# A change to a kernel

A Trainium2 kernel in raw Bass. Each change is traced through the code before it is run; then its result is given, and at the end why.

## The inputs

From the reference program:

~~~python
kernel_name = 'mk_seq_postln_d1_jaxref_r8_83b021'
~~~

The reference program's inputs, by name, type and shape:

~~~text
L0_attn_embeddings: float32 [8, 512, 128]
L0_attn_W_Q: float32 [128, 128]
L0_attn_W_K: float32 [128, 128]
L0_attn_W_V: float32 [128, 128]
L0_ffn_gate_w: float32 [128, 8]
L0_ffn_gate_b: float32 [8]
L0_ffn_w1: float32 [8, 128, 512]
L0_ffn_b1: float32 [8, 512]
L0_ffn_w2: float32 [8, 512, 128]
L0_ffn_b2: float32 [8, 128]
L0_ffn_ln_g: float32 [128]
L0_ffn_ln_b: float32 [128]
~~~

## The kernel

This version passes the check below. Parts that the changes do not touch are left out, as marked.

~~~python
from contextlib import ExitStack
import concourse.bass as bass
from concourse import mybir
F32 = mybir.dt.float32
F16 = mybir.dt.float16
BF16 = mybir.dt.bfloat16
I32 = mybir.dt.int32
U32 = mybir.dt.uint32
U8 = mybir.dt.uint8
ALU = mybir.AluOpType
ACT = mybir.ActivationFunctionType
AX = mybir.AxisListType
P = 128
GROUPS = (3, 5)
UNROLL = 8
LAG = 2
TEMPERATURE = 0.9
EPS = 1e-5
WSCALE = 64.0
MASKED = -1e30
RSQRT_MAGIC = float(0x5F3759DF)
def moe_block(nc, emb, W_Q, W_K, W_V, gate_w, gate_b, w1, b1, w2, b2, ln_g, ln_b, out):
    B, S, D = emb.shape
    E, _, F = w1.shape
    TB = S // P
    NT = B * TB
    N = NT * P
    FC = F // P
    TOPK = 2
    SCALE = float(D) ** -0.5
# ... lines 31 to 37 left out
    J = sum(group_tiles)
    PREFILL = J // B
    assert J % B == 0
    ROW = D + 2
    GATE, BACK = D, D + 1
    slots = nc.dram_tensor("slots", [J * P, ROW], F32, kind="Internal").ap()
    returned = nc.dram_tensor("returned", [TOPK * N + J * P, D], F32, kind="Internal").ap()
    ctx = ExitStack()
    with ctx:
        def sb(name, shape, dt=F32):
            return ctx.enter_context(nc.sbuf_tensor(name, shape, dt))
        def sem(name):
            return ctx.enter_context(nc.semaphore(name))
# ... lines 51 to 54 left out
        before = sb("before", [P, P], F16)
# ... lines 56 to 68 left out
        OFF = [P * i * (i + 1) // 2 for i in range(TB + 1)]
        probs = sb("probs", [P, OFF[TB]])
        probsT = sb("probsT", [P, OFF[TB]])
        negmax = sb("negmax", [P, NT])
        rowsum = sb("rowsum", [P, NT])
        rinv = sb("rinv", [P, TB])
        z = sb("z", [P, TB, D])
        stats = sb("stats", [P, TB, 6])
        moments = sb("moments", [P, TB, 2])
        rstd = sb("rstd", [P, TB])
        var, square = sb("var", [P, TB]), sb("square", [P, TB])
        xn = sb("xn", [P, TB, D])
        xnT = sb("xnT", [P, S])
        x1 = sb("x1", [P, NT, D])
        gw = sb("gw", [P, E])
        gb = sb("gb", [P, E])
        lng = sb("lng", [P, D])
        lnb = sb("lnb", [P, D])
        logits = sb("logits", [P, TB, E])
# ... lines 88 to 93 left out
        NG = max(GROUPS) * TB * TOPK
        total = sb("total", [P, NG, E])
        running = sb("running", [P, NG, E])
        place = sb("place", [P, NG, E])
# ... lines 98 to 103 left out
        HB = 4
# ... lines 105 to 107 left out
        rows = sb("rows", [P, TOPK, NT, ROW])
        W = 2 * F
        wf = sb("wf", [P, W])
        PART = 2 * W + P
        experts = sb("experts", [P, E * PART], F16)
        BW, LO = F + D, 32
        bias_f = sb("bias_f", [LO + E, BW])
        bias_t = sb("bias_t", [LO + E, BW], F16)
        bias = sb("bias", [P, BW], F16)
# ... lines 117 to 124 left out
        SETS = [(0, group_b0[1] * TB, 0), (group_b0[1] * TB, mid, 1), (mid, NT, 1)]
# ... lines 126 to 130 left out
        bank = [ctx.enter_context(nc.psum_tensor(f"bank{i}", [P, 512], F32)) for i in range(8)]
        A0, A1, S01, S2, S3, T0, T1, O = bank
# ... lines 133 to 141 left out
        ew_loaded = sem("ew_loaded")
        prefilled = sem("prefilled")
        wT_psum, wT_ready = sem("wT_psum"), sem("wT_ready")
        m_psum, m_ready = sem("m_psum"), sem("m_ready")
        xT_psum, xT_ready = sem("xT_psum"), sem("xT_ready")
        g_psum, g_ready = sem("g_psum"), sem("g_ready")
        v_psum, v_ready = sem("v_psum"), sem("v_ready")
        scores_psum, negmax_ready = sem("scores_psum"), sem("negmax_ready")
        probs_ready = sem("probs_ready")
        pT_psum, pT_act, pT_dve = sem("pT_psum"), sem("pT_act"), sem("pT_dve")
        attn_psum, attn_read = sem("attn_psum"), sem("attn_read")
        dve_step = sem("dve_step")
        xn_ready, xnT_psum, xnT_ready = sem("xn_ready"), sem("xnT_psum"), sem("xnT_ready")
        halves_ready, x1_kept = sem("halves_ready"), sem("x1_kept")
        x1b_ready = sem("x1b_ready")
        rows_copied = [sem(f"rows_copied{g}") for g in range(len(GROUPS))]
        logits_psum, logits_read = sem("logits_psum"), sem("logits_read")
        chosen_ready = sem("chosen_ready")
        route_psum, route_read = sem("route_psum"), sem("route_read")
        egap_ready = sem("egap_ready")
        dispatch_ready = sem("dispatch_ready")
        dispatched = [sem(f"dispatched{g}") for g in range(len(GROUPS))]
        ws_ready = sem("ws_ready")
# ... lines 165 to 175 left out
        moments_ready, normed = sem("moments_ready"), sem("normed")
        scaled, summed = sem("scaled"), sem("summed")
        res_ready, stored = sem("res_ready"), sem("stored")
        NCONST = 14
        UNITS = 3
        UNIT = [(0, 1), (2,), (3,)]
        block = ctx.enter_context(nc.Block())
        emb_t = emb.rearrange("b (t p) d -> b p t d", p=P)
        out_t = out.rearrange("b (t p) d -> b p t d", p=P)
        def chunks(e, low):
            return experts[:, bass.ds(e * PART, 2 * W)].rearrange("p (c k d) -> p c k d", k=2, d=P)[:, :, low, :]
        @block.sync
        def _(sp):
            def batch(x, b):
                return x[b] if isinstance(b, int) else x[bass.ds(b, 1)].rearrange("a p t d -> (a p) t d")
            def copies(b, group):
                tiles = bass.ds(b * TB, TB)
                sp.wait_ge(xn_ready, b + 1)
                sp.dma_start(x1[:, tiles, :], xn[:]).then_inc(x1_kept, 16)
                sp.wait_ge(halves_ready, b + 1)
                sp.dma_start(rows[:, 1, tiles, 0:D], rows[:, 0, tiles, 0:D]).then_inc(rows_copied[group], 16)
            def load_x_in(b):
                sp.wait_ge(xT_psum, b)
                sp.dma_start(x_in[:], batch(emb_t, b)).then_inc(x_in_loaded, 16)
            def load_x_res(b):
                sp.wait_ge(attn_read, b)
                sp.dma_start(x_res[:], batch(emb_t, b)).then_inc(x_res_loaded, 16)
            def beside_step(b, group):
                load_x_in(b + 2)
                copies(b - 1, group)
                load_x_res(b + 1)
# ... lines 207 to 228 left out
            for g in range(len(GROUPS)):
                sp.wait_ge(dispatched[g], 16 * TOPK * GROUPS[g] * TB)
                i0, i1 = group_first[g] // UNROLL, (group_first[g] + group_tiles[g]) // UNROLL
                def slot_loads(i, first=False):
                    if not first:
                        sp.wait_ge(meta_loaded, 16 * i)
# ... lines 235 to 238 left out
                    for s in range(UNROLL):
# ... lines 240 to 242 left out
                        elif s >= HB:
                            sp.wait_ge(slotT_psum, s - HB + 1)
                        sp.dma_start(slot_x[:, s % HB, :], slots[bass.ds(first_slot + s * P, P), 0:D]).then_inc(slot_loaded[s % HB], 16)
                if i0 == 0:
                    slot_loads(0, first=True)
# ... lines 248 to 264 left out
        def _(pe):
            def transpose_x(b):
                pe.wait_ge(x_in_loaded, (b + 1) * 16)
                if not isinstance(b, int) or b:
                    pe.wait_ge(v_ready, b)
                for t in range(TB):
                    m = nc.tensor.transpose(A0[:, t * P:(t + 1) * P], x_in[:, t, :], ident[:])
                m.then_inc(xT_psum, 1)
            def project_g(b):
                pe.wait_ge(xT_ready, b + 1)
                nc.tensor.matmul(A0[:], mqk[:], xT[:], start=True, stop=True).then_inc(g_psum, 1)
            def project_v(b):
                pe.wait_ge(g_ready, b + 1)
                for t in range(TB):
                    m = nc.tensor.matmul(A0[:, t * P:(t + 1) * P], xT[:, t * P:(t + 1) * P], wv[:], start=True, stop=True)
                m.then_inc(v_psum, 1)
            def scores(b):
                pe.wait_ge(g_ready, b + 1)
                if not isinstance(b, int) or b:
                    pe.wait_ge(probs_ready, b * UNITS)
                for u in range(UNITS):
                    for i in UNIT[u]:
                        nc.tensor.matmul(score[i], gT[:, i * P:(i + 1) * P], xT[:, 0:(i + 1) * P], start=True, stop=False)
                        m = nc.tensor.matmul(score[i][:, i * P:(i + 1) * P], ident_b[:], mask[:], start=False, stop=True)
                    m.then_inc(scores_psum, 1)
            def transpose_probs(b, u):
                bk = (T0, T1, T0)[u]
                pe.wait_ge(probs_ready, b * UNITS + (u + 1))
                if u == 2:
                    pe.wait_ge(pT_act, b * 2 + 1)
                elif u == 0:
                    if not isinstance(b, int) or b:
                        pe.wait_ge(pT_act, b * 2)
                elif not isinstance(b, int) or b:
                    pe.wait_ge(pT_dve, b)
                o0 = OFF[UNIT[u][0]]
                for i in UNIT[u]:
                    for j in range(i + 1):
                        o = OFF[i] + j * P
                        m = nc.tensor.transpose(bk[:, o - o0:o - o0 + P], probs[:, o:o + P], ident[:])
                m.then_inc(pT_psum, 1)
            def weigh_values(b, u):
                if u == 1:
                    pe.wait_ge(pT_dve, b + 1)
                else:
                    pe.wait_ge(pT_act, b * 2 + (1 if u == 0 else 2))
                if u == 0:
                    pe.wait_ge(v_ready, b + 1)
                    if not isinstance(b, int) or b:
                        pe.wait_ge(attn_read, b)
                for i in UNIT[u]:
                    for j in range(i + 1):
                        o = OFF[i] + j * P
                        m = nc.tensor.matmul(O[:, i * P:(i + 1) * P], probsT[:, o:o + P], v[:, j, :],
                                             start=(j == 0), stop=(j == i))
                if u == UNITS - 1:
                    m.then_inc(attn_psum, 1)
            def transpose_xn(b):
                pe.wait_ge(xn_ready, b + 1)
                if not isinstance(b, int) or b:
                    pe.wait_ge(logits_read, b)
                for t in range(TB):
                    m = nc.tensor.transpose(A1[:, t * P:(t + 1) * P], xn[:, t, :], ident[:])
                m.then_inc(xnT_psum, 1)
            def gate(b):
                pe.wait_ge(xnT_ready, b + 1)
                for t in range(TB):
                    m = nc.tensor.matmul(A1[:, t * E:(t + 1) * E], xnT[:, t * P:(t + 1) * P], gw[:], start=True, stop=True)
                m.then_inc(logits_psum, 1)
            def step(b, first=False, last=False, routed=False):
                if not last:
                    transpose_x(b + 1)
                transpose_probs(b, 0)
                if routed:
                    pe.wait_ge(route_read, 1)
                transpose_probs(b, 1)
                if not last:
                    project_g(b + 1)
                weigh_values(b, 0)
                transpose_probs(b, 2)
                weigh_values(b, 1)
                if not first:
                    transpose_xn(b - 1)
                weigh_values(b, 2)
                if not first:
                    gate(b - 1)
                if not last:
                    project_v(b + 1)
                    scores(b + 1)
            def prefix_sums(g):
                last_b = group_b0[g] + GROUPS[g]
                pe.wait_ge(chosen_ready, last_b)
                pe.wait_ge(pT_dve, min(last_b + 2, B))
                t0, n = group_b0[g] * TB, GROUPS[g] * TB
                picked = chosen[:, :, t0:t0 + n, :].rearrange("p k t e -> p k (t e)")
                w = TOPK * n * E
                halves = (T1, O)
                if g:
                    pe.wait_ge(attn_read, last_b)
                else:
                    pe.wait_ge(attn_read, last_b + 2)
                nc.tensor.matmul(halves[0][:, 0:w].rearrange("p (k c) -> p k c", k=TOPK), before[:], picked, start=True, stop=True)
                nc.tensor.matmul(halves[1][:, 0:w].rearrange("p (k c) -> p k c", k=TOPK), ones_h[:], picked, start=True, stop=True).then_inc(route_psum, 1)
            pe.wait_ge(const_ready, NCONST)
            pe.wait_ge(w_loaded, 48)
# ... lines 370 to 379 left out
            ROUTE_AT = group_b0[1] + 2
# ... lines 381 to 392 left out
            pe.wait_ge(bias_ready, 5)
            pe.wait_ge(dispatch_ready, 2)
            pe.wait_ge(logits_read, B)
            def transpose_slots(i, s):
                pe.wait_ge(slot_loaded[s % HB], i * (UNROLL // HB * 16) + (s // HB + 1) * 16)
                src = slot_x[:, s % HB, :].bitcast(F16)
                dst = psT[s % 2][:, 0:P].bitcast(F16)
                for k in range(2):
                    m = nc.tensor.transpose(dst[:, k * P:(k + 1) * P], src[:, k * D:(k + 1) * D], ident_h[:])
                m.then_inc(slotT_psum, 1)
            def of_expert(col, n, offset):
                return experts[:].bitcast(U8)[:, 2 * col:][:, bass.ds(offset, 2 * n)].bitcast(F16)
            def expand(i, s, e):
                pe.wait_ge(slotT_ready, i * UNROLL + (s + 1))
                xh, xl = slot_xT[:, s % 2, 0:P], slot_xT[:, s % 2, P:2 * P]
                picked = of_expert(2 * W, P, e)
                for c in range(FC):
                    o = psH[s % 2][:, c * P:(c + 1) * P]
                    high, low = of_expert(2 * c * P, P, e), of_expert((2 * c + 1) * P, P, e)
                    nc.tensor.matmul(o, high, xh, start=True, stop=False)
                    nc.tensor.matmul(o, high, xl, start=False, stop=False)
                    nc.tensor.matmul(o, low, xh, start=False, stop=False)
                    m = nc.tensor.matmul(o, bias[:, c * P:(c + 1) * P], picked, start=False, stop=True)
                m.then_inc(h_psum, 1)
            def contract(j, s, e):
                pe.wait_ge(h_split, j + 1)
                both, main = psY[s % HB][:, 0:2 * D], psY[s % HB][:, 0:D]
                for c in range(FC):
                    col, rows_c = 2 * (F + c * D), slice(c * P, (c + 1) * P)
                    if c == FC - 1:
                        nc.tensor.matmul(main, of_expert(2 * W, P, e), bias[:, F:BW], start=False, stop=False)
                        nc.tensor.matmul(main, hl[:, s % HB, rows_c], of_expert(col, D, e), start=False, stop=False)
                    m = nc.tensor.matmul(both, hh[:, s % HB, rows_c], of_expert(col, 2 * D, e), start=(c == 0), stop=(c == FC - 1))
                    if c < FC - 1:
                        nc.tensor.matmul(main, hl[:, s % HB, rows_c], of_expert(col, D, e), start=False, stop=False)
                m.then_inc(y_psum, 1)
            def expert_numbers(first, n):
                _, e = nc.values_load_multi_w_load_instructions(expert_of[0:1, bass.ds(first, n)],
                                                                engines=[mybir.EngineType.PE], min_val=0, max_val=E - 1,
                                                                skip_runtime_bounds_check_because="assign() computes 0 .. E - 1")
                return [pe.snap(x * (2 * PART)) for x in e]
            def body(i, last=False):
                e = expert_numbers(i * UNROLL, UNROLL + LAG)
                for s in range(UNROLL):
                    if s < UNROLL - 1:
                        transpose_slots(i, s + 1)
                    elif not last:
                        transpose_slots(i + 1, 0)
                    if not isinstance(i, int) or i or s >= LAG:
                        contract(i * UNROLL + s - LAG, (s - LAG) % UNROLL, e[s])
                    expand(i, s, e[s + LAG])
# ... lines 444 to 452 left out
        def _(act):
            def copy_g(b):
                act.wait_ge(g_psum, b + 1)
                nc.scalar.activation(gT[:], A0[:], ACT.Copy).then_inc(g_ready, 1)
            def copy_v(b):
                act.wait_ge(v_psum, b + 1)
                nc.scalar.activation(v[:].rearrange("p t d -> p (t d)"), A0[:], ACT.Copy).then_inc(v_ready, 1)
            def copy_xnT(b):
                act.wait_ge(xnT_psum, b + 1)
                nc.scalar.activation(xnT[:], A1[:], ACT.Copy).then_inc(xnT_ready, 1)
            def copy_probsT(b, u):
                act.wait_ge(pT_psum, b * UNITS + (u + 1))
                a, n = OFF[UNIT[u][0]], OFF[UNIT[u][-1] + 1] - OFF[UNIT[u][0]]
                nc.scalar.activation(probsT[:, a:a + n], T0[:, 0:n], ACT.Copy).then_inc(pT_act, 1)
            def exponentials(b):
                for u in range(UNITS):
                    act.wait_ge(negmax_ready, b * UNITS + (u + 1))
                    for i in UNIT[u]:
                        col = bass.ds(b * TB + i, 1)
                        m = nc.scalar.activation(probs[:, OFF[i]:OFF[i + 1]], score[i], ACT.Exp,
                                                 bias=negmax[:, col], accum_out=rowsum[:, col])
                    m.then_inc(probs_ready, 1)
            def copy_xT(b):
                act.wait_ge(xT_psum, b + 1)
                nc.scalar.activation(xT[:], A0[:], ACT.Copy).then_inc(xT_ready, 1)
            def load_expert(e):
                if not isinstance(e, int) or e:
                    act.wait_ge(wl_ready, e)
                act.dma_start(wf[:, 0:F], w1[bass.ds(e, 1)].rearrange("a p f -> (a p) f")).then_inc(ew_loaded, 16)
                act.dma_start(wf[:, F:W].rearrange("p (c d) -> p c d", c=FC),
                             w2[bass.ds(e, 1)].rearrange("a (c p) d -> p (a c) d", p=P)).then_inc(ew_loaded, 16)
            def prefill(b):
                act.dma_start(slots[bass.ds(b * (PREFILL * P), PREFILL * P), :].rearrange("(j p) w -> p j w", p=P),
                             y[:, bass.ds(b * PREFILL, PREFILL), :]).then_inc(prefilled, 16)
            def weights_high(e):
                act.wait_ge(ws_ready, e + 1)
                nc.scalar.activation(chunks(e, 0), wf[:].rearrange("p (c d) -> p c d", d=P), ACT.Copy).then_inc(wh_ready, 1)
            def step(b, first=False, last=False):
                if not last:
                    copy_xT(b + 1)
                copy_probsT(b, 0)
                if not last:
                    copy_g(b + 1)
                if not first:
                    load_expert(b)
                prefill(b)
                copy_probsT(b, 2)
                if not first:
                    copy_xnT(b - 1)
                if not last:
                    copy_v(b + 1)
                    exponentials(b + 1)
                weights_high(b)
            def gate_exp(g):
                t0, n = group_b0[g] * TB, GROUPS[g] * TB
                act.wait_ge(chosen_ready, group_b0[g] + GROUPS[g])
                nc.scalar.activation(egap[:, t0:t0 + n], gap[:, t0:t0 + n], ACT.Exp,
                                     scale=1.0 / TEMPERATURE).then_inc(egap_ready, 1)
            load_expert(0)
            act.wait_ge(const_ready, NCONST)
            act.wait_ge(wT_psum, 1)
            nc.scalar.activation(wqkT[:], A1[:, 0:2 * P], ACT.Copy).then_inc(wT_ready, 1)
            act.wait_ge(m_psum, 1)
            nc.scalar.activation(mqk[:], A1[:, 2 * P:3 * P], ACT.Copy, scale=SCALE).then_inc(m_ready, 1)
            copy_xT(0)
            copy_g(0)
            copy_v(0)
            exponentials(0)
            step(0, first=True)
            ROUTE_AT = group_b0[1] + 2
            with act.Fori(1, ROUTE_AT) as b:
                step(b)
            gate_exp(0)
            with act.Fori(ROUTE_AT, B - 1) as b:
                step(b)
            step(B - 1, last=True)
            copy_xnT(B - 1)
            gate_exp(1)
            def copy_slots(j, s):
                act.wait_ge(slotT_psum, j + 1)
                nc.scalar.activation(slot_xT[:, s % 2, :], psT[s % 2][:, 0:P].bitcast(F16), ACT.Copy).then_inc(slotT_ready, 1)
            def gelu(j, s):
                act.wait_ge(h_psum, j + 1)
                nc.scalar.activation(h[:, s % 2, :], psH[s % 2][:], ACT.Gelu, scale=1.0 / WSCALE).then_inc(gelu_ready, 1)
            def weigh_low(j, s):
                nc.scalar.activation(y_low[:, s % HB, :], psY[s % HB][:, D:2 * D], ACT.Copy,
                                     scale=slot_meta[:, bass.ds(j, 1), 0:1].rearrange("p a d -> p (a d)")).then_inc(y_low_ready, 1)
            def body(i, last=False):
                act.wait_ge(meta_loaded, (i + 1) * 16)
                for s in range(UNROLL):
                    if s < UNROLL - 1 or not last:
                        copy_slots(i * UNROLL + (s + 1), s + 1)
                    gelu(i * UNROLL + s, s)
                    if not isinstance(i, int) or i or s >= LAG:
                        weigh_low(i * UNROLL + (s - LAG), (s - LAG) % UNROLL)
# ... lines 548 to 552 left out
            for s in range(LAG):
                act.wait_ge(y_psum, J - LAG + s + 1)
                weigh_low(J - LAG + s, (J - LAG + s) % UNROLL)
            def normalise(i, second):
                t0, t1, g = SETS[i]
                act.wait_ge(moments_ready, len(SETS) * second + i + 1)
                for u0, u1 in ((t0, (t0 + t1) // 2), ((t0 + t1) // 2, t1)):
                    for t in range(u0, u1):
                        m = nc.scalar.activation(pair[second][:, t, :], pair[0][:, t, :], ACT.Identity,
                                                 bias=sum_shift[:, t:t + 1], scale=sum_rstd[:, t:t + 1])
                    m.then_inc(res_ready if second else normed, 1)
            for second in (0, 1):
                for i in range(len(SETS)):
                    normalise(i, second)
        @block.vector
        def _(dve):
            chain = [0]
            def link(ins):
                chain[0] += 1
                ins.then_inc(dve_step, 1)
                dve.wait_ge(dve_step, chain[0])
            def maxima(b):
                for u in range(UNITS):
                    dve.wait_ge(scores_psum, b * UNITS + (u + 1))
                    for i in UNIT[u]:
                        m = nc.vector.reduce_max(negmax[:, bass.ds(b * TB + i, 1)], score[i], AX.X, negate=True)
                    m.then_inc(negmax_ready, 1)
            def copy_probsT(b):
                dve.wait_ge(pT_psum, b * UNITS + 2)
                a, n = OFF[2], OFF[3] - OFF[2]
                nc.vector.tensor_copy(probsT[:, a:a + n], T1[:, 0:n]).then_inc(pT_dve, 1)
            def residual(b):
                dve.wait_ge(attn_psum, b + 1)
                nc.vector.reciprocal(rinv[:], rowsum[:, bass.ds(b * TB, TB)])
                dve.drain()
                dve.wait_ge(x_res_loaded, (b + 1) * 16)
                for t in range(TB):
                    m = nc.vector.scalar_tensor_tensor(out=z[:, t, :], in0=O[:, t * P:(t + 1) * P], scalar=rinv[:, t:t + 1],
                                                       in1=x_res[:, t, :], op0=ALU.mult, op1=ALU.add)
                m.then_inc(attn_read, 1)
            def rsqrt_step(i, r, variance, tmp):
                v = nc.vector
                if i == 0:
                    v.tensor_scalar(r.bitcast(I32), variance.bitcast(I32), -0.5, RSQRT_MAGIC, ALU.mult, ALU.add)
                elif i in (1, 5):
                    v.tensor_tensor(tmp, r, r, ALU.mult)
                elif i == 2:
                    v.tensor_tensor(tmp, tmp, variance, ALU.mult)
                elif i == 3:
                    v.scalar_tensor_tensor(out=tmp, in0=tmp, scalar=-10.0 / 3.0, in1=tmp, op0=ALU.add, op1=ALU.mult)
                elif i == 4:
                    v.scalar_tensor_tensor(out=r, in0=tmp, scalar=5.0, in1=r, op0=ALU.add, op1=ALU.mult)
                elif i == 6:
                    v.scalar_tensor_tensor(out=tmp, in0=tmp, scalar=-0.5 * 0.375 ** 3, in1=variance, op0=ALU.mult, op1=ALU.mult)
                else:
                    v.scalar_tensor_tensor(out=r, in0=tmp, scalar=1.5 * 0.375, in1=r, op0=ALU.add, op1=ALU.mult)
            def norm_and_choose(b, norm=True, choose=True):
                v = nc.vector
                c = b - 1
                tiles, ctiles = (bass.ds(x * TB, TB) for x in (b, c))
                if norm:
                    dve.wait_ge(attn_read, b + 1)
                    for t in range(TB):
                        v.bn_stats(stats[:, t, :], z[:, t, :])
                if choose:
                    dve.wait_ge(logits_psum, b)
                    v.tensor_tensor(logits[:], A1[:, 0:TB * E].rearrange("p (t e) -> p t e", t=TB),
                                    gb[:].rearrange("p (a e) -> p a e", a=1).broadcast_to([P, TB, E]), ALU.add).then_inc(logits_read, 1)
                dve.drain()
                if norm:
                    for t in range(TB):
                        v.bn_aggr(moments[:, t, :], stats[:, t, :])
                if choose:
                    for t in range(TB):
                        v.max(top[:, t, :], logits[:, t, :])
                dve.drain()
                if norm:
                    v.tensor_scalar(var[:].rearrange("p (t a) -> p t a", a=1), moments[:, :, 1:2], EPS, None, ALU.add)
                if choose:
                    for t in range(TB):
                        v.max_index(topi[:, t, :], top[:, t, :], logits[:, t, :])
                    v.tensor_tensor(gap[:, ctiles].rearrange("p (t a) -> p t a", a=1), top[:, :, 1:2], top[:, :, 0:1], ALU.subtract)
                dve.drain()
                if norm:
                    rsqrt_step(0, rstd[:], var[:], square[:])
                if choose:
                    for k in range(TOPK):
                        m = v.tensor_tensor(chosen[:, k, ctiles, :],
                                            expert_id[:].rearrange("p (a e) -> p a e", a=1).broadcast_to([P, TB, E]),
                                            topi[:, :, k:k + 1].broadcast_to([P, TB, E]), ALU.is_equal)
                    m.then_inc(chosen_ready, 1)
                if norm:
                    for i in range(1, 8):
                        dve.drain()
                        rsqrt_step(i, rstd[:], var[:], square[:])
                    dve.drain()
                    if not isinstance(b, int) or b:
                        dve.wait_ge(xnT_psum, b)
                        dve.wait_ge(x1_kept, b * 16)
                    for t in range(TB):
                        m = v.tensor_scalar(xn[:, t, :], z[:, t, :], moments[:, t, 0:1], rstd[:, t:t + 1],
                                            ALU.subtract, ALU.mult)
                    m.then_inc(xn_ready, 1)
                    dve.drain()
                    halves = rows[:].bitcast(F16)
                    v.tensor_copy(halves[:, 0, tiles, 0:D], xn[:])
                    dve.drain()
                    v.tensor_tensor(halves[:, 0, tiles, D:2 * D], xn[:], halves[:, 0, tiles, 0:D], ALU.subtract).then_inc(halves_ready, 1)
            def step(b, first=False, last=False):
                copy_probsT(b)
                residual(b)
                if not last:
                    maxima(b + 1)
                norm_and_choose(b, choose=not first)
            def split_biases():
                dve.wait_ge(bias_loaded, 64)
                v, low = nc.vector, slice(LO, LO + E)
                v.tensor_scalar(bias_f[low, :], bias_f[low, :], WSCALE, None, ALU.mult).then_inc(bias_ready, 1)
                v.tensor_scalar(bias[0:E, :], bias_f[0:E, :], WSCALE, None, ALU.mult).then_inc(bias_ready, 1)
                dve.wait_ge(bias_ready, 2)
                v.tensor_copy(bias_t[low, :], bias_f[low, :]).then_inc(bias_ready, 1)
                dve.wait_ge(bias_ready, 3)
                v.tensor_tensor(bias[low, :], bias_f[low, :], bias_t[low, :], ALU.subtract).then_inc(bias_ready, 2)
            def assign(g):
                t0, n = group_b0[g] * TB, GROUPS[g] * TB
                m, w = TOPK * n, TOPK * n * E
                dve.wait_ge(route_psum, g + 1)
                pre, tot = T1[:, 0:w], O[:, 0:w]
                flat = lambda x: x[:, 0:m, :].rearrange("p m e -> p (m e)")
                nc.vector.tensor_copy(flat(place), pre)
                link(nc.vector.tensor_copy(flat(total), tot))
                nc.vector.memset(rinv[0:1, 0:1], 0.0).then_inc(route_read, 1)
                for e in range(E):
                    ins = nc.vector.tensor_tensor_scan(running[:, 0:m, e], ones[:, 0:m], total[:, 0:m, e], 0.0,
                                                       ALU.mult, ALU.add)
                link(ins)
                link(nc.vector.tensor_scalar(padded_i[:], running[:, m - 1, :], float(P - 1), None, ALU.add))
                link(nc.vector.tensor_scalar(padded_i[:], padded_i[:], -P, None, ALU.bitwise_and))
                link(nc.vector.tensor_copy(padded[:], padded_i[:]))
                link(nc.vector.tensor_tensor_scan(ends[:], ones[:, 0:E], padded[:], 0.0, ALU.mult, ALU.add))
                link(nc.vector.tensor_tensor(base[:], ends[:], padded[:], ALU.subtract))
                link(nc.vector.tensor_tensor(flat(place), flat(place), flat(running), ALU.add))
                link(nc.vector.tensor_tensor(flat(place), flat(place), flat(total), ALU.subtract))
                link(nc.vector.tensor_tensor(place[:, 0:m, :], place[:, 0:m, :],
                                             base[:].rearrange("p (a e) -> p a e", a=1).broadcast_to([P, m, E]), ALU.add))
                for k in range(TOPK):
                    ins = nc.vector.tensor_tensor(place[:, k * n:(k + 1) * n, :], place[:, k * n:(k + 1) * n, :],
                                                  chosen[:, k, t0:t0 + n, :], ALU.mult)
                link(ins)
                link(nc.vector.tensor_reduce(slot_f[:, 0:m], place[:, 0:m, :], AX.X, ALU.add))
                link(nc.vector.tensor_scalar(slot_of[:, g, 0:m], slot_f[:, 0:m], float(group_first[g] * P), None, ALU.add))
                nt = group_tiles[g]
                link(nc.vector.tensor_tensor(passed[:, 0:nt, :],
                                             tile_start[:, 0:nt].rearrange("p (t a) -> p t a", a=1).broadcast_to([1, nt, E]),
                                             ends[0:1, :].rearrange("p (a e) -> p a e", a=1).broadcast_to([1, nt, E]), ALU.is_ge))
                link(nc.vector.tensor_reduce(passed_n[:, 0:nt], passed[:, 0:nt, :], AX.X, ALU.add))
                j0 = LAG + group_first[g]
                link(nc.vector.tensor_scalar(expert_of[:, j0:j0 + nt], passed_n[:, 0:nt], float(E - 1), None, ALU.min))
                dve.wait_ge(egap_ready, g + 1)
                link(nc.vector.tensor_scalar(p1[:, t0:t0 + n], egap[:, t0:t0 + n], WSCALE, WSCALE, ALU.mult, ALU.add))
                link(nc.vector.reciprocal(p1[:, t0:t0 + n], p1[:, t0:t0 + n]))
                col = lambda k: rows[:, k, t0:t0 + n, GATE]
                nc.vector.tensor_copy(col(0), p1[:, t0:t0 + n])
                link(nc.vector.tensor_tensor(col(1), p1[:, t0:t0 + n], egap[:, t0:t0 + n], ALU.mult))
                nc.vector.memset(rinv[0:1, 0:1], 0.0).then_inc(dispatch_ready, 1)
            nc.vector.memset(ones[:], 1.0).then_inc(ones_ready, 1)
            dve.wait_ge(ones_ready, 1)
            dve.wait_ge(small_loaded, 64)
            dve.wait_ge(const_ready, NCONST)
            maxima(0)
            ROUTE_AT = group_b0[1] + 2
            split_biases()
            step(0, first=True)
            with dve.Fori(1, ROUTE_AT) as b:
                step(b)
            assign(0)
            with dve.Fori(ROUTE_AT, B - 1) as b:
                step(b)
            step(B - 1, last=True)
            norm_and_choose(B, norm=False)
            assign(1)
            def split(i, s):
                dve.wait_ge(gelu_ready, i * UNROLL + (s + 1))
                nc.vector.tensor_copy(hh[:, s % HB, :], h[:, s % 2, :])
                dve.drain()
                nc.vector.tensor_tensor(hl[:, s % HB, :], h[:, s % 2, :], hh[:, s % HB, :], ALU.subtract).then_inc(h_split, 1)
            def weigh(j, s):
                tile = bass.ds(j, 1)
                flat = "p a d -> p (a d)"
                dve.wait_ge(y_low_ready, j + 1)
                nc.vector.scalar_tensor_tensor(out=y[:, tile, 0:D].rearrange(flat), in0=psY[s % HB][:, 0:D],
                                               scalar=slot_meta[:, tile, 0:1].rearrange(flat), in1=y_low[:, s % HB, :],
                                               op0=ALU.mult, op1=ALU.add).then_inc(y_ready, 1)
            def body(i):
                dve.wait_ge(meta_loaded, (i + 1) * 16)
                for s in range(UNROLL):
                    split(i, s)
                    if not isinstance(i, int) or i or s >= LAG:
                        weigh(i * UNROLL + (s - LAG), (s - LAG) % UNROLL)
# ... lines 752 to 756 left out
            def set_moments(i, second):
# ... lines 758 to 771 left out
                nc.vector.scalar_tensor_tensor(out=sum_shift[:, t0:t1].rearrange(one, a=1), in0=sum_moments[:, t0:t1, 0:1], scalar=-1.0,
                                               in1=rstd_.rearrange(one, a=1), op0=ALU.mult, op1=ALU.mult).then_inc(moments_ready, 1)
            for i, (t0, t1, g) in enumerate(SETS):
                dve.wait_ge(pair_loaded[i], 16 * TOPK)
# ... lines 776 to 782 left out
        def _(pool):
# ... lines 784 to 801 left out
            g.iota(tile_start[:], [[P, max(group_tiles)]], base=0, channel_multiplier=0,
                   allow_small_or_imprecise_dtypes=True).then_inc(const_ready, 1)
            g.iota(rows[:, :, :, BACK].bitcast(I32), [[N, TOPK], [P, NT]], base=0, channel_multiplier=1).then_inc(const_ready, 1)
            g.memset(y[:], 0.0).then_inc(made, 1)
            pool.wait_ge(made, 4)
            g.iota(y[:, :, BACK].bitcast(I32), [[P, J]], base=TOPK * N, channel_multiplier=1).then_inc(const_ready, 1)
            g.memset(expert_of[:], 0).then_inc(const_ready, 1)
            g.memset(bias[:], 0.0).then_inc(const_ready, 1)
            by_expert = experts[:].rearrange("p (e m) -> p e m", e=E)[:, :, 2 * W:PART]
            g.memset(by_expert, 0.0).then_inc(made, 1)
# ... lines 812 to 817 left out
            def split_weights(e):
                pool.wait_ge(ew_loaded, e * 32 + 32)
                g.tensor_tensor(wf[:], wf[:], wscale[:].broadcast_to([P, W]), ALU.mult).then_inc(ws_ready, 1)
                pool.wait_ge(wh_ready, e + 1)
                g.tensor_tensor(chunks(e, 1), wf[:].rearrange("p (c d) -> p c d", d=P), chunks(e, 0), ALU.subtract).then_inc(wl_ready, 1)
            def dispatch(gr, t0, t1):
                n = GROUPS[gr] * TB
                for t in range(t0, t1):
                    for k in range(TOPK):
                        c = k * n + t
                        g.indirect_dma_start(slots, bass.IndirectOffsetOnAxis(ap=slot_of[:, gr, c:c + 1], axis=0),
                                             rows[:, k, group_b0[gr] * TB + t, :], None).then_inc(dispatched[gr], 16)
            split_first = group_b0[1] + 2
            with pool.Fori(0, split_first) as e:
                split_weights(e)
            parts = E - split_first
            for i in range(parts):
                split_weights(split_first + i)
                if i == 0:
                    pool.wait_ge(dispatch_ready, 1)
                    pool.wait_ge(prefilled, 16 * -(-group_tiles[0] // PREFILL))
                    pool.wait_ge(rows_copied[0], 16 * GROUPS[0])
                n = GROUPS[0] * TB
                dispatch(0, n * i // parts, n * (i + 1) // parts)
            pool.wait_ge(dispatch_ready, 2)
            pool.wait_ge(prefilled, 16 * B)
            pool.wait_ge(rows_copied[1], 16 * GROUPS[1])
            dispatch(1, 0, GROUPS[1] * TB)
            pool.wait_ge(x1_kept, 16 * B)
            for b in range(B):
                tiles = slice(b * TB, (b + 1) * TB)
# ... lines 849 to 857 left out
            for t0, t1, _ in SETS:
                half = (t0 + t1) // 2
                for u0, u1 in ((t0, half), (half, t1)):
# ... lines 861 to 863 left out
                    g.tensor_tensor(z_, z_, lng[:].rearrange("p (a d) -> p a d", a=1).broadcast_to([P, u1 - u0, D]),
                                    ALU.mult).then_inc(scaled, 1)
                    pool.wait_ge(scaled, n)
                    g.tensor_tensor(z_, z_, x1[:, u0:u1, :], ALU.add).then_inc(summed, 1)
_INS = ["L0_attn_embeddings", "L0_attn_W_Q", "L0_attn_W_K", "L0_attn_W_V", "L0_ffn_gate_w", "L0_ffn_gate_b",
        "L0_ffn_w1", "L0_ffn_b1", "L0_ffn_w2", "L0_ffn_b2", "L0_ffn_ln_g", "L0_ffn_ln_b"]
def kernel(**inputs):
# ... lines 871 to 876 left out
    for name in _INS:
        a = _np.ascontiguousarray(inputs[name])
        arrays[f"in_{name}_dram"] = a
        args.append(nc.dram_tensor(f"in_{name}_dram", a.shape, _mybir.dt.from_np(a.dtype), kind="ExternalInput").ap())
    shape = arrays["in_L0_attn_embeddings_dram"].shape
    args.append(nc.dram_tensor("out_0_dram", shape, _mybir.dt.float32, kind="ExternalOutput").ap())
# ... lines 883 to 886 left out
~~~

## The check

Each version is built for the chip and then run in the instruction-level simulator with its race detector on. The run must end, and the outputs must be finite and agree with the reference within bounds. A version can fail by a data race, a semaphore race, a deadlock, NaN or inf, wrong values, a read of memory that it has not written, or a refusal by the build. The simulator fills memory that was never written with NaN and refuses most reads of bytes that still belong to an earlier tile.

## Change 1, to the kernel above

~~~diff
--- before.py
+++ after.py
@@ -75,7 +75,7 @@
         z = sb("z", [P, TB, D])
         stats = sb("stats", [P, TB, 6])
         moments = sb("moments", [P, TB, 2])
-        rstd = sb("rstd", [P, TB])
+        rstd, shift = sb("rstd", [P, TB]), sb("shift", [P, TB])
         var, square = sb("var", [P, TB]), sb("square", [P, TB])
         xn = sb("xn", [P, TB, D])
         xnT = sb("xnT", [P, S])
@@ -148,10 +148,11 @@
         v_psum, v_ready = sem("v_psum"), sem("v_ready")
         scores_psum, negmax_ready = sem("scores_psum"), sem("negmax_ready")
         probs_ready = sem("probs_ready")
-        pT_psum, pT_act, pT_dve = sem("pT_psum"), sem("pT_act"), sem("pT_dve")
+        pT_psum, pT_ready = sem("pT_psum"), sem("pT_ready")
         attn_psum, attn_read = sem("attn_psum"), sem("attn_read")
         dve_step = sem("dve_step")
         xn_ready, xnT_psum, xnT_ready = sem("xn_ready"), sem("xnT_psum"), sem("xnT_ready")
+        rstd_ready, high_ready = sem("rstd_ready"), sem("high_ready")
         halves_ready, x1_kept = sem("halves_ready"), sem("x1_kept")
         x1b_ready = sem("x1b_ready")
         rows_copied = [sem(f"rows_copied{g}") for g in range(len(GROUPS))]
@@ -182,6 +183,8 @@
         block = ctx.enter_context(nc.Block())
         emb_t = emb.rearrange("b (t p) d -> b p t d", p=P)
         out_t = out.rearrange("b (t p) d -> b p t d", p=P)
+        def halves_of(b):
+            return rows[:].bitcast(F16)[:, 0, bass.ds(b * TB, TB), :]
         def chunks(e, low):
             return experts[:, bass.ds(e * PART, 2 * W)].rearrange("p (c k d) -> p c k d", k=2, d=P)[:, :, low, :]
         @block.sync
@@ -291,12 +294,9 @@
                 bk = (T0, T1, T0)[u]
                 pe.wait_ge(probs_ready, b * UNITS + (u + 1))
                 if u == 2:
-                    pe.wait_ge(pT_act, b * 2 + 1)
-                elif u == 0:
-                    if not isinstance(b, int) or b:
-                        pe.wait_ge(pT_act, b * 2)
-                elif not isinstance(b, int) or b:
-                    pe.wait_ge(pT_dve, b)
+                    pe.wait_ge(pT_ready, b * UNITS + 1)
+                elif u == 0 and (not isinstance(b, int) or b):
+                    pe.wait_ge(pT_ready, b * UNITS)
                 o0 = OFF[UNIT[u][0]]
                 for i in UNIT[u]:
                     for j in range(i + 1):
@@ -304,10 +304,7 @@
                         m = nc.tensor.transpose(bk[:, o - o0:o - o0 + P], probs[:, o:o + P], ident[:])
                 m.then_inc(pT_psum, 1)
             def weigh_values(b, u):
-                if u == 1:
-                    pe.wait_ge(pT_dve, b + 1)
-                else:
-                    pe.wait_ge(pT_act, b * 2 + (1 if u == 0 else 2))
+                pe.wait_ge(pT_ready, b * UNITS + (u + 1))
                 if u == 0:
                     pe.wait_ge(v_ready, b + 1)
                     if not isinstance(b, int) or b:
@@ -343,18 +340,18 @@
                 weigh_values(b, 0)
                 transpose_probs(b, 2)
                 weigh_values(b, 1)
+                weigh_values(b, 2)
                 if not first:
                     transpose_xn(b - 1)
-                weigh_values(b, 2)
-                if not first:
-                    gate(b - 1)
                 if not last:
                     project_v(b + 1)
                     scores(b + 1)
+                if not first:
+                    gate(b - 1)
             def prefix_sums(g):
                 last_b = group_b0[g] + GROUPS[g]
                 pe.wait_ge(chosen_ready, last_b)
-                pe.wait_ge(pT_dve, min(last_b + 2, B))
+                pe.wait_ge(pT_ready, UNITS * min(last_b + 2, B))
                 t0, n = group_b0[g] * TB, GROUPS[g] * TB
                 picked = chosen[:, :, t0:t0 + n, :].rearrange("p k t e -> p k (t e)")
                 w = TOPK * n * E
@@ -463,7 +460,17 @@
             def copy_probsT(b, u):
                 act.wait_ge(pT_psum, b * UNITS + (u + 1))
                 a, n = OFF[UNIT[u][0]], OFF[UNIT[u][-1] + 1] - OFF[UNIT[u][0]]
-                nc.scalar.activation(probsT[:, a:a + n], T0[:, 0:n], ACT.Copy).then_inc(pT_act, 1)
+                nc.scalar.activation(probsT[:, a:a + n], (T0, T1, T0)[u][:, 0:n], ACT.Copy).then_inc(pT_ready, 1)
+            def normalise_x(b, first=False):
+                act.wait_ge(rstd_ready, b + 1)
+                if not first:
+                    act.wait_ge(x1_kept, b * 16)
+                    act.wait_ge(halves_ready, b)
+                for t in range(TB):
+                    m = nc.scalar.activation(xn[:, t, :], z[:, t, :], ACT.Identity, bias=shift[:, t:t + 1], scale=rstd[:, t:t + 1])
+                m.then_inc(xn_ready, 1)
+                act.wait_ge(xn_ready, b + 1)
+                nc.scalar.activation(halves_of(b)[:, :, 0:D], xn[:], ACT.Copy).then_inc(high_ready, 1)
             def exponentials(b):
                 for u in range(UNITS):
                     act.wait_ge(negmax_ready, b * UNITS + (u + 1))
@@ -491,6 +498,7 @@
                 if not last:
                     copy_xT(b + 1)
                 copy_probsT(b, 0)
+                copy_probsT(b, 1)
                 if not last:
                     copy_g(b + 1)
                 if not first:
@@ -498,6 +506,7 @@
                 prefill(b)
                 copy_probsT(b, 2)
                 if not first:
+                    normalise_x(b - 1, first=isinstance(b, int) and b == 1)
                     copy_xnT(b - 1)
                 if not last:
                     copy_v(b + 1)
@@ -520,12 +529,14 @@
             exponentials(0)
             step(0, first=True)
             ROUTE_AT = group_b0[1] + 2
-            with act.Fori(1, ROUTE_AT) as b:
+            step(1)
+            with act.Fori(2, ROUTE_AT) as b:
                 step(b)
             gate_exp(0)
             with act.Fori(ROUTE_AT, B - 1) as b:
                 step(b)
             step(B - 1, last=True)
+            normalise_x(B - 1)
             copy_xnT(B - 1)
             gate_exp(1)
             def copy_slots(j, s):
@@ -577,15 +588,13 @@
                     for i in UNIT[u]:
                         m = nc.vector.reduce_max(negmax[:, bass.ds(b * TB + i, 1)], score[i], AX.X, negate=True)
                     m.then_inc(negmax_ready, 1)
-            def copy_probsT(b):
-                dve.wait_ge(pT_psum, b * UNITS + 2)
-                a, n = OFF[2], OFF[3] - OFF[2]
-                nc.vector.tensor_copy(probsT[:, a:a + n], T1[:, 0:n]).then_inc(pT_dve, 1)
             def residual(b):
                 dve.wait_ge(attn_psum, b + 1)
                 nc.vector.reciprocal(rinv[:], rowsum[:, bass.ds(b * TB, TB)])
                 dve.drain()
                 dve.wait_ge(x_res_loaded, (b + 1) * 16)
+                if not isinstance(b, int) or b:
+                    dve.wait_ge(xn_ready, b)
                 for t in range(TB):
                     m = nc.vector.scalar_tensor_tensor(out=z[:, t, :], in0=O[:, t * P:(t + 1) * P], scalar=rinv[:, t:t + 1],
                                                        in1=x_res[:, t, :], op0=ALU.mult, op1=ALU.add)
@@ -609,7 +618,7 @@
             def norm_and_choose(b, norm=True, choose=True):
                 v = nc.vector
                 c = b - 1
-                tiles, ctiles = (bass.ds(x * TB, TB) for x in (b, c))
+                ctiles = bass.ds(c * TB, TB)
                 if norm:
                     dve.wait_ge(attn_read, b + 1)
                     for t in range(TB):
@@ -646,23 +655,18 @@
                         dve.drain()
                         rsqrt_step(i, rstd[:], var[:], square[:])
                     dve.drain()
-                    if not isinstance(b, int) or b:
-                        dve.wait_ge(xnT_psum, b)
-                        dve.wait_ge(x1_kept, b * 16)
-                    for t in range(TB):
-                        m = v.tensor_scalar(xn[:, t, :], z[:, t, :], moments[:, t, 0:1], rstd[:, t:t + 1],
-                                            ALU.subtract, ALU.mult)
-                    m.then_inc(xn_ready, 1)
-                    dve.drain()
-                    halves = rows[:].bitcast(F16)
-                    v.tensor_copy(halves[:, 0, tiles, 0:D], xn[:])
-                    dve.drain()
-                    v.tensor_tensor(halves[:, 0, tiles, D:2 * D], xn[:], halves[:, 0, tiles, 0:D], ALU.subtract).then_inc(halves_ready, 1)
+                    v.scalar_tensor_tensor(out=shift[:].rearrange("p (t a) -> p t a", a=1), in0=moments[:, :, 0:1], scalar=-1.0,
+                                           in1=rstd[:].rearrange("p (t a) -> p t a", a=1), op0=ALU.mult, op1=ALU.mult).then_inc(rstd_ready, 1)
+            def low_halves(b):
+                dve.wait_ge(high_ready, b + 1)
+                x_high, x_low = halves_of(b)[:, :, 0:D], halves_of(b)[:, :, D:2 * D]
+                nc.vector.tensor_tensor(x_low, xn[:], x_high, ALU.subtract).then_inc(halves_ready, 1)
             def step(b, first=False, last=False):
-                copy_probsT(b)
                 residual(b)
                 if not last:
                     maxima(b + 1)
+                if not first:
+                    low_halves(b - 1)
                 norm_and_choose(b, choose=not first)
             def split_biases():
                 dve.wait_ge(bias_loaded, 64)
@@ -679,9 +683,9 @@
                 dve.wait_ge(route_psum, g + 1)
                 pre, tot = T1[:, 0:w], O[:, 0:w]
                 flat = lambda x: x[:, 0:m, :].rearrange("p m e -> p (m e)")
-                nc.vector.tensor_copy(flat(place), pre)
+                link(nc.vector.tensor_copy(flat(place), pre))
                 link(nc.vector.tensor_copy(flat(total), tot))
-                nc.vector.memset(rinv[0:1, 0:1], 0.0).then_inc(route_read, 1)
+                dve.sem_inc(route_read, 1)
                 for e in range(E):
                     ins = nc.vector.tensor_tensor_scan(running[:, 0:m, e], ones[:, 0:m], total[:, 0:m, e], 0.0,
                                                        ALU.mult, ALU.add)
@@ -714,7 +718,7 @@
                 col = lambda k: rows[:, k, t0:t0 + n, GATE]
                 nc.vector.tensor_copy(col(0), p1[:, t0:t0 + n])
                 link(nc.vector.tensor_tensor(col(1), p1[:, t0:t0 + n], egap[:, t0:t0 + n], ALU.mult))
-                nc.vector.memset(rinv[0:1, 0:1], 0.0).then_inc(dispatch_ready, 1)
+                dve.sem_inc(dispatch_ready, 1)
             nc.vector.memset(ones[:], 1.0).then_inc(ones_ready, 1)
             dve.wait_ge(ones_ready, 1)
             dve.wait_ge(small_loaded, 64)
@@ -729,6 +733,7 @@
             with dve.Fori(ROUTE_AT, B - 1) as b:
                 step(b)
             step(B - 1, last=True)
+            low_halves(B - 1)
             norm_and_choose(B, norm=False)
             assign(1)
             def split(i, s):
~~~

### Trace

1. The hunks in order.
 - `shift` [P, TB] is new beside `rstd`.
 - `pT_act` and `pT_dve` merge into `pT_ready`; `rstd_ready` and `high_ready` are new.
 - `halves_of(b)` views `rows` as F16.
 - PE: `transpose_probs` and `weigh_values` wait on `pT_ready`; `weigh_values(b, 2)` moves ahead of `transpose_xn(b - 1)`, and `gate(b - 1)` moves behind `scores(b + 1)`; `prefix_sums` changes its wait.
 - ACT: copies all three probsT units (banks T0, T1, T0) and gains `normalise_x` (`xn`, high halves); `step(1)` is peeled.
 - DVE: loses `copy_probsT` and the xn/halves writes; `residual` waits on `xn_ready`; `shift` and `low_halves` are new.
 - `assign`: the `place` copy is linked, and two memset increments become `dve.sem_inc`.

2. `pT_ready` counts. ACT copies in order u = 0, 1, 2, so unit u of batch b ends at 3b+u+1.
 - `transpose_probs(b, 0)` waits 3b: at b=1 that is 3, all of batch 0.
 - Unit 1 has no wait of its own. Is T1 still being read? The value 3b, already met on the same PE queue for unit 0, includes copy (b-1, 1). Closed.
 - Unit 2 rewrites T0 after 3b+1, the T0 copy of unit 0. Closed.
 - `weigh_values(b, u)` waits 3b+u+1, its own unit. At b=7 the last value is 24.

3. Can ACT overwrite `probsT` under PE reads? Copy (b+1, u) waits `pT_psum` 3(b+1)+u+1. That increment sits on a transpose behind `weigh_values(b, 2)`, and the Trainium skill's TensorE page says matmuls start and complete in program order. `probs` is rewritten by `exponentials(b+1)` only after ACT met `pT_psum` 3b+3. Closed.

4. `xn` loses its DVE waits `xnT_psum` and `x1_kept`. Who protects old `xn` from `normalise_x(b)`?
 - SP's DMA read: `act.wait_ge(x1_kept, b * 16)`. Copy b waits `xn_ready` b+1, so no later DMA can fill the count early.
 - DVE's `low_halves(b-1)`: `act.wait_ge(halves_ready, b)`.
 - PE's transposes of b-1: `copy_xnT(b - 1)` waited `xnT_psum` b earlier in ACT order.
 - Batch 0 needs none; `step(1)` is static, so `first` is true there, and the Fori starts at 2.
 These three readers are covered.

5. ACT reads its own `xn` for the high half: `act.wait_ge(xn_ready, b + 1)` separates them. `low_halves` waits `high_ready` b+1, which follows that. SP's rows copy waits `halves_ready` b+1, so both the ACT high half and the DVE low half have landed before it reads columns 0:D. Dispatch waits `rows_copied`.

6. `z`, `rstd`, `shift`: does DVE overwrite them under ACT? `residual(b)` waits `xn_ready` b before writing `z`; that increment is on the last of `normalise_x(b-1)`, which read all three. `rstd` and `shift` are rewritten later on DVE. In the other direction, rsqrt step 7 is followed by `dve.drain()`, and `rstd_ready` rides on the shift instruction behind it, so both values are finished for ACT. `moments` is drained well before. Operands are SBUF, fp32, [P, TB, 1], with an immediate scalar; ACT Identity with [P,1] bias and scale is already in use in `normalise`.

7. Does the value match? z·rstd + (−mean·rstd) equals (z − mean)·rstd up to rounding; the high half is the F16 rounding and the low half is the remainder.

8. Deadlock, first trip. DVE step 0 gives `rstd_ready` 1. PE step 1 runs `weigh_values(1, 2)` (`attn_psum` 2) before `transpose_xn(0)`; its probsT copies come before `normalise_x(0)` on ACT. `normalise_x(0)` gives `xn_ready` 1, which releases `residual(1)` and `transpose_xn(0)`. PE then does `project_v(2)` and `scores(2)`; `maxima(2)` on DVE needs just those. `low_halves(0)` follows, then logits from `gate(0)`, which needs `xnT_ready` 1 from ACT. No edge points backwards.

9. Middle trip b=4. `normalise_x(3)` needs `rstd_ready` 4 (DVE step 3), `x1_kept` 48 (copies of 0..2) and `halves_ready` 3 (DVE step 3). SP's `copies(3)` now waits until `low_halves(3)` in DVE step 4, behind `maxima(5)`. Does that hold back a load that `scores(5)` needs? x_in 5 is loaded by `beside_step(3)`, ahead of `copies(2)`, and x_res 4 at its end. No cycle. SP's first and last trips are left out.

10. Last trip b=7. `normalise_x(7)` needs `rstd_ready` 8, `x1_kept` 112 and `halves_ready` 7 (`low_halves(6)` in DVE step 7). `low_halves(7)` precedes the choose-only call, which needs logits 8 from `gate(7)`. The PE tail call lies in left-out lines. The order holds.

11. A1 after the PE move: `transpose_xn(b-1)` waits `logits_read` b-1; `copy_xnT` reads; `gate` waits `xnT_ready` b. No A1 writer comes between. `xnT` is rewritten only after `xnT_psum` of a transpose behind the previous gate. Score banks still wait `probs_ready`.

12. `prefix_sums(0)`: last_b=3, `pT_ready` 3·5=15, so ACT has read T1 through batch 4. `prefix_sums(1)` waits 24. O is guarded by `attn_read` 5 and 8. `transpose_probs(5, 1)` waits `route_read` before overwriting T1, and `weigh_values(5, 0)` follows that for O. `assign(0)` sits after DVE step 4 and needs `egap_ready`, issued by ACT before its step 5. No cycle.

13. `dve.sem_inc` replaces engine increments. The Trainium skill's PSUM page warns that a sequencer increment is no completion signal. Is each reader finished? `route_read`: both PSUM copies are linked, and `link` waits `dve_step` for each. `dispatch_ready`: `link` waits for the col(1) write; col(0) precedes it on VectorE, which that skill calls strict FIFO, and the last `link` increment comes on completion. The DVE queue cannot pass its wait before the increment. Removed memsets touched only `rinv`, which nothing needed.

14. Weighing. No fault was found. The riskiest new access is ACT's overwrite of `xn` in `normalise_x`, closed by `act.wait_ge(x1_kept, b * 16)`, `act.wait_ge(halves_ready, b)` and the earlier `copy_xnT` wait. Second is the sequencer increment, closed by `link`. What remains uncertain is SP's left-out order. The forecast is a pass.

Verdict before the run: it passes the check (chance of passing: 85 in 100).

### Result

The version passed the check.

## Why change 1 passed

A near version failed with a data race:

~~~text
RaceCondition: Single-core race (core 0)
WRITE(rinv) without proper synchronization with prior op WRITE(rinv) which is DVE instruction #227, but this WRITE is only synchronized with DVE instructions through #226.
Prior Instruction I-3243 : DVE Memset wait:S[dve_step]>=19 out=[dt.float32@rinv_set:[[4, 1], [1, 1]]] mode=Const constant=0  update:S[dispatch_ready]++1
Current Instruction I-3252 : DVE Reciprocal out=[dt.float32@rinv_set:[[4, 128], [1, 4]]] in=[dt.float32@rowsum_set:R[DVE_tmp_3257][[32, 128], [1, 4]]] 
~~~

From that version to this one:

~~~diff
--- before.py
+++ after.py
@@ -684,7 +684,7 @@
                 pre, tot = T1[:, 0:w], O[:, 0:w]
                 flat = lambda x: x[:, 0:m, :].rearrange("p m e -> p (m e)")
-                nc.vector.tensor_copy(flat(place), pre)
+                link(nc.vector.tensor_copy(flat(place), pre))
                 link(nc.vector.tensor_copy(flat(total), tot))
-                nc.vector.memset(rinv[0:1, 0:1], 0.0).then_inc(route_read, 1)
+                dve.sem_inc(route_read, 1)
                 for e in range(E):
                     ins = nc.vector.tensor_tensor_scan(running[:, 0:m, e], ones[:, 0:m], total[:, 0:m, e], 0.0,
@@ -719,5 +719,5 @@
                 nc.vector.tensor_copy(col(0), p1[:, t0:t0 + n])
                 link(nc.vector.tensor_tensor(col(1), p1[:, t0:t0 + n], egap[:, t0:t0 + n], ALU.mult))
-                nc.vector.memset(rinv[0:1, 0:1], 0.0).then_inc(dispatch_ready, 1)
+                dve.sem_inc(dispatch_ready, 1)
             nc.vector.memset(ones[:], 1.0).then_inc(ones_ready, 1)
             dve.wait_ge(ones_ready, 1)
~~~

The easiest place to break was the hand-off at the end of `assign`. In the near version the increment of `dispatch_ready` rode on `nc.vector.memset(rinv[0:1, 0:1], 0.0)`, a write to `rinv` that nothing on VectorE waited for. The message pairs that Memset (I-3243, `update:S[dispatch_ready]++1`) with the next Reciprocal (I-3252), which is `nc.vector.reciprocal(rinv[:], rowsum[:, bass.ds(b * TB, TB)])` in `residual`: it is "only synchronized with DVE instructions through #226", and the Memset is #227. The rule comes from the message: two writes of the same bytes on VectorE need a synchronization between them.

In this version `dve.sem_inc(dispatch_ready, 1)` writes no memory, so the pair is gone. The increment still follows finished data, because `link(nc.vector.tensor_tensor(col(1), ...))` ends in `dve.wait_ge(dve_step, chain[0])`. The earlier memset, for `route_read`, goes the same way; there `link(nc.vector.tensor_copy(flat(place), pre))` and the linked `total` copy finish both PSUM reads before the increment.

The passing kernel before the change had both memsets too. There the DVE `step` began with `copy_probsT(b)` and `residual` drained only after its reciprocal; what satisfied the detector is likely the semaphore path from `pT_dve` through PE's `attn_psum`, which the change removes from DVE.

On a chip. No chip run of this version is shown, and a pass in the simulator leaves that open.

The trace in hindsight. The forecast was right. Step 13 decided it: both `link` waits stand before the `sem_inc` lines. Its words "Removed memsets touched only `rinv`, which nothing needed" miss that the memset for `dispatch_ready`, if kept, would itself be the hazard against the next reciprocal, as the near run shows.

Step 9's "x_res 4 at its end" holds: `beside_step(3)` ends with `load_x_res(b + 1)`, which is batch 4 and waits `attn_read` 4. 

The counts recompute: `pT_ready` 15 and 24, `x1_kept` 48 and 112. The pass settles the doubt about SP's order in the simulator. Steps 9 and 10 rest partly on left-out SP and PE lines.

To carry over. When an instruction exists only to carry a semaphore increment, check the bytes it writes against the next reader or writer on the same engine; when a sequencer increment replaces it, check that a completion wait for the data, or an explicit drain, stands between the data instruction and the increment.
